# FFN stage: rounding passes moved from VectorE to ScalarE, part of the elementwise products and subtractions moved to GpSimd, with new semaphores

A Trainium2 kernel in raw Bass, reviewed for correctness before it was run.

## The reference

~~~python
import numpy as np
import jax
import jax.numpy as jnp
def _softmax(x, axis=-1):
    return jax.nn.softmax(x, axis=axis)
def _gelu(x):
    return jax.nn.gelu(x, approximate=True)
def _silu(x):
    return jax.nn.silu(x)
def _sigmoid(x):
    return jax.nn.sigmoid(x)
def _layernorm(x, axis=-1, eps=1e-05):
    m = jnp.mean(x, axis=axis, keepdims=True)
    v = jnp.var(x, axis=axis, keepdims=True)
    return (x - m) / jnp.sqrt(v + eps)
def _scatter_add(tgt, idx, src, axis=0):
    return tgt.at[idx].add(src)
def _segment_sum(src, seg, n):
    return jax.ops.segment_sum(src, seg, n)
kernel_name = 'mk_xattn_ffn_d1_seqx_r4_dea7b6'
def setup_inputs(seed: int=0):
    np.random.seed(seed)
    _w = jnp.asarray
    def _rec_inputs():
        import jax
        import jax.numpy as jnp
        _rk = jax.random.key(seed)
        x = 0.002226 + 0.9996 * jax.random.normal(jax.random.fold_in(_rk, 1), (4, 512, 256), jnp.float32)
        _lenS = 512 - jax.random.randint(jax.random.fold_in(_rk, 7), (4,), 0, max(1, 512 // 4) + 1, jnp.int32)
        _lenS2 = 1024 - jax.random.randint(jax.random.fold_in(_rk, 8), (4,), 0, max(1, 1024 // 4) + 1, jnp.int32)
        _ctx_1024P = jax.random.normal(jax.random.fold_in(_rk, 11), (4, 16, 256), jnp.float32)
        _ctx_1024c = jax.random.dirichlet(jax.random.fold_in(_rk, 511), 0.3 * jnp.ones((16,), jnp.float32), (4, 1024))
        _ctx_1024t = jnp.einsum('bsk,bkd->bsd', _ctx_1024c, _ctx_1024P)
        _ctx_1024t = _ctx_1024t * jax.lax.rsqrt(jnp.mean(jnp.square(_ctx_1024t)) + 1e-12) * 0.953939
        ctx_1024 = -7.10856e-05 + 0.999911 * (_ctx_1024t + 0.3 * jax.random.normal(jax.random.fold_in(_rk, 611), (4, 1024, 256), jnp.float32))
        return (x, ctx_1024)
    x, ctx_1024 = _rec_inputs()
    def _L0_xattn_setup():
        import jax, jax.numpy as jnp
        import numpy as np
        DIM = 256
        HEAD_DIM = 64
        NUM_HEADS = 8
        INNER = HEAD_DIM * NUM_HEADS
        ROT_DIM = HEAD_DIM
        ROPE_BASE = 10000.0
        EPS = 1e-05
        def layer_norm(x, g, b):
            mu = jnp.mean(x, axis=-1, keepdims=True)
            var = jnp.var(x, axis=-1, keepdims=True)
            return (x - mu) * jax.lax.rsqrt(var + EPS) * g + b
        def rope_rotate_k(k):
            n = k.shape[1]
            half = ROT_DIM // 2
            inv_freq = 1.0 / ROPE_BASE ** (jnp.arange(0, ROT_DIM, 2, dtype=jnp.float32) / ROT_DIM)
            theta = jnp.arange(n, dtype=jnp.float32)[:, None] * inv_freq[None, :]
            angles = jnp.concatenate([theta, theta], axis=-1)
            cos = jnp.cos(angles)[None, :, None, :].astype(k.dtype)
            sin = jnp.sin(angles)[None, :, None, :].astype(k.dtype)
            k_rope, k_pass = (k[..., :ROT_DIM], k[..., ROT_DIM:])
            neg_half = jnp.concatenate([-k_rope[..., half:], k_rope[..., :half]], axis=-1)
            k_rope = k_rope * cos + neg_half * sin
            return jnp.concatenate([k_rope, k_pass], axis=-1)
        key = jax.random.key(seed)
        ks = jax.random.split(key, 5)
        b, n, m = (8, 2048, 64)
        s = 1.0 / np.sqrt(DIM)
        return {'x': jax.random.normal(ks[0], (b, n, DIM), jnp.float32), 'latents': jax.random.normal(ks[1], (b, m, DIM), jnp.float32), 'gamma_x': jnp.ones((DIM,), jnp.float32), 'beta_x': jnp.zeros((DIM,), jnp.float32), 'gamma_l': jnp.ones((DIM,), jnp.float32), 'beta_l': jnp.zeros((DIM,), jnp.float32), 'Wq': jax.random.normal(ks[2], (DIM, INNER), jnp.float32) * s, 'Wkv': jax.random.normal(ks[3], (DIM, 2 * INNER), jnp.float32) * s, 'Wo': jax.random.normal(ks[4], (INNER, DIM), jnp.float32) * (1.0 / np.sqrt(INNER))}
    _L0_xattn_all = _L0_xattn_setup()
    _L0_xattn_in = {k: v for k, v in _L0_xattn_all.items() if k in ('gamma_x', 'beta_x', 'gamma_l', 'beta_l', 'Wq', 'Wkv', 'Wo')}
    del _L0_xattn_all
    def _L0_ffn_setup():
        import jax, jax.numpy as jnp
        import numpy as np
        BLOCK = 32
        W_BITS = 4
        ACT_BITS = 16
        def act_qdq(x):
            qmax = 2.0 ** (ACT_BITS - 1) - 1.0
            scale = jnp.maximum(jnp.max(jnp.abs(x)) / qmax, 1e-12)
            return jnp.clip(jnp.round(x / scale), -qmax - 1.0, qmax) * scale
        def fixed_qdq_u16(x):
            scale = 1.0 / 65536.0
            return jnp.clip(jnp.round(x / scale), 0.0, 65535.0) * scale
        def lpbq_dequant(w):
            O, I = w.shape
            qmax = 2.0 ** (W_BITS - 1) - 1.0
            wb = w.reshape(O, I // BLOCK, BLOCK)
            s = jnp.maximum(jnp.max(jnp.abs(wb), axis=-1, keepdims=True) / qmax, 1e-12)
            wq = jnp.clip(jnp.round(wb / s), -qmax - 1.0, qmax) * s
            return wq.reshape(O, I)
        key = jax.random.key(seed)
        k1, k2, k3, k4 = jax.random.split(key, 4)
        B, S, H, I = (2, 1024, 256, 768)
        x = jax.random.normal(k1, (B, S, H), jnp.float32)
        w_gate = jax.random.normal(k2, (I, H), jnp.float32) * 0.02
        w_up = jax.random.normal(k3, (I, H), jnp.float32) * 0.02
        w_down = jax.random.normal(k4, (H, I), jnp.float32) * 0.02
        return {'x': x, 'w_gate': w_gate, 'w_up': w_up, 'w_down': w_down}
    _L0_ffn_all = _L0_ffn_setup()
    _L0_ffn_in = {k: v for k, v in _L0_ffn_all.items() if k in ('w_gate', 'w_up', 'w_down')}
    del _L0_ffn_all
    return {'x': x, 'ctx_1024': ctx_1024, 'L0_xattn_gamma_x': _L0_xattn_in['gamma_x'], 'L0_xattn_beta_x': _L0_xattn_in['beta_x'], 'L0_xattn_gamma_l': _L0_xattn_in['gamma_l'], 'L0_xattn_beta_l': _L0_xattn_in['beta_l'], 'L0_xattn_Wq': _L0_xattn_in['Wq'], 'L0_xattn_Wkv': _L0_xattn_in['Wkv'], 'L0_xattn_Wo': _L0_xattn_in['Wo'], 'L0_ffn_w_gate': _L0_ffn_in['w_gate'], 'L0_ffn_w_up': _L0_ffn_in['w_up'], 'L0_ffn_w_down': _L0_ffn_in['w_down']}
def reference(x, ctx_1024, L0_xattn_gamma_x, L0_xattn_beta_x, L0_xattn_gamma_l, L0_xattn_beta_l, L0_xattn_Wq, L0_xattn_Wkv, L0_xattn_Wo, L0_ffn_w_gate, L0_ffn_w_up, L0_ffn_w_down):
    import jax
    import jax.numpy as jnp
    def _L0_xattn_ref(x, latents, gamma_x, beta_x, gamma_l, beta_l, Wq, Wkv, Wo):
        import jax, jax.numpy as jnp
        import numpy as np
        DIM = 256
        HEAD_DIM = 64
        NUM_HEADS = 8
        INNER = HEAD_DIM * NUM_HEADS
        ROT_DIM = HEAD_DIM
        ROPE_BASE = 10000.0
        EPS = 1e-05
        def layer_norm(x, g, b):
            mu = jnp.mean(x, axis=-1, keepdims=True)
            var = jnp.var(x, axis=-1, keepdims=True)
            return (x - mu) * jax.lax.rsqrt(var + EPS) * g + b
        def rope_rotate_k(k):
            n = k.shape[1]
            half = ROT_DIM // 2
            inv_freq = 1.0 / ROPE_BASE ** (jnp.arange(0, ROT_DIM, 2, dtype=jnp.float32) / ROT_DIM)
            theta = jnp.arange(n, dtype=jnp.float32)[:, None] * inv_freq[None, :]
            angles = jnp.concatenate([theta, theta], axis=-1)
            cos = jnp.cos(angles)[None, :, None, :].astype(k.dtype)
            sin = jnp.sin(angles)[None, :, None, :].astype(k.dtype)
            k_rope, k_pass = (k[..., :ROT_DIM], k[..., ROT_DIM:])
            neg_half = jnp.concatenate([-k_rope[..., half:], k_rope[..., :half]], axis=-1)
            k_rope = k_rope * cos + neg_half * sin
            return jnp.concatenate([k_rope, k_pass], axis=-1)
        b, n, _ = x.shape
        m = latents.shape[1]
        h, d = (NUM_HEADS, HEAD_DIM)
        scale = d ** (-0.5)
        xn = layer_norm(x, gamma_x, beta_x)
        ln = layer_norm(latents, gamma_l, beta_l)
        q = (ln @ Wq).reshape(b, m, h, d)
        kv_x = xn @ Wkv
        k_x, v_x = (kv_x[..., :INNER], kv_x[..., INNER:])
        kv_l = ln @ Wkv
        k_l, v_l = (kv_l[..., :INNER], kv_l[..., INNER:])
        k_x = k_x.reshape(b, n, h, d)
        v_x = v_x.reshape(b, n, h, d)
        k_x = rope_rotate_k(k_x)
        q = jnp.transpose(q, (0, 2, 1, 3)) * scale
        k_x = jnp.transpose(k_x, (0, 2, 1, 3))
        v_x = jnp.transpose(v_x, (0, 2, 1, 3))
        k_l = jnp.transpose(k_l.reshape(b, m, h, d), (0, 2, 1, 3))
        v_l = jnp.transpose(v_l.reshape(b, m, h, d), (0, 2, 1, 3))
        k = jnp.concatenate([k_x, k_l], axis=2)
        v = jnp.concatenate([v_x, v_l], axis=2)
        sim = jnp.einsum('bhid,bhjd->bhij', q, k)
        attn = jax.nn.softmax(sim, axis=-1)
        out = jnp.einsum('bhij,bhjd->bhid', attn, v)
        out = jnp.transpose(out, (0, 2, 1, 3)).reshape(b, m, INNER)
        return out @ Wo
    def _L0_ffn_ref(x, w_gate, w_up, w_down):
        import jax, jax.numpy as jnp
        import numpy as np
        BLOCK = 32
        W_BITS = 4
        ACT_BITS = 16
        def act_qdq(x):
            qmax = 2.0 ** (ACT_BITS - 1) - 1.0
            scale = jnp.maximum(jnp.max(jnp.abs(x)) / qmax, 1e-12)
            return jnp.clip(jnp.round(x / scale), -qmax - 1.0, qmax) * scale
        def fixed_qdq_u16(x):
            scale = 1.0 / 65536.0
            return jnp.clip(jnp.round(x / scale), 0.0, 65535.0) * scale
        def lpbq_dequant(w):
            O, I = w.shape
            qmax = 2.0 ** (W_BITS - 1) - 1.0
            wb = w.reshape(O, I // BLOCK, BLOCK)
            s = jnp.maximum(jnp.max(jnp.abs(wb), axis=-1, keepdims=True) / qmax, 1e-12)
            wq = jnp.clip(jnp.round(wb / s), -qmax - 1.0, qmax) * s
            return wq.reshape(O, I)
        x = act_qdq(x)
        up = act_qdq(x @ lpbq_dequant(w_up).T)
        gate = act_qdq(x @ lpbq_dequant(w_gate).T)
        sig = fixed_qdq_u16(jax.nn.sigmoid(gate))
        gate = act_qdq(gate * sig)
        o = act_qdq(gate * up)
        return o @ lpbq_dequant(w_down).T
    x = x + _L0_xattn_ref(ctx_1024, _layernorm(x, axis=-1), L0_xattn_gamma_x, L0_xattn_beta_x, L0_xattn_gamma_l, L0_xattn_beta_l, L0_xattn_Wq, L0_xattn_Wkv, L0_xattn_Wo)
    x = x + _L0_ffn_ref(_layernorm(x, axis=-1), L0_ffn_w_gate, L0_ffn_w_up, L0_ffn_w_down)
    return x
_drawn_inputs = setup_inputs
def setup_inputs(seed=0):
    import zlib
    import numpy as np
    out = dict(_drawn_inputs(seed))
    spreads = {'L0_xattn_gamma_x': (1.0, 0.2),
     'L0_xattn_beta_x': (0.0, 0.1),
     'L0_xattn_gamma_l': (1.0, 0.6),
     'L0_xattn_beta_l': (0.0, 0.1)}
    factors = {}
    for name, (base, spread) in spreads.items():
        noise = np.random.default_rng([zlib.crc32(name.encode()), seed]).standard_normal(out[name].shape)
        drawn = base * np.exp(spread * noise) if base else spread * noise
        out[name] = jnp.asarray(drawn.astype(out[name].dtype))
    for name, factor in factors.items():
        out[name] = (out[name] * factor).astype(out[name].dtype)
    return out
~~~

## The kernel before

This version passed the check below.

Parts that the change does not touch are left out, as marked.

~~~python
from contextlib import ExitStack
import concourse.bass as bass
from concourse import mybir
F32 = mybir.dt.float32
F32R = mybir.dt.float32r
ALU = mybir.AluOpType
ACT = mybir.ActivationFunctionType
AX = mybir.AxisListType
B, NQ, NC, D = 4, 512, 1024, 256
H, HD = 8, 64
INNER = H * HD
NK = NC + NQ
QT = NQ // 128
KT = NK // 128
PAIRS = H // 2
DK = D // 128
FF = 768
BLK = 32
EPS = 1e-5
SCALE = float(HD) ** -0.5
KC = KT // QT
def slot_jobs(l, last):
# ... lines 23 to 43 left out
FIRST_JOBS = [("LN", g, k) for g in range(3) for k in range(DK)] + [
    ("Q", 0, 0), ("K", 0, 0), ("K", 0, 2), ("K", 0, 1),
    ("V", 0, 0), ("VT", 0, 0), ("V", 0, 1)]
V_WEIGHTS = {(0, 1): 1, (1, 3): 2, (3, 3): 3, (5, 3): 4, (8, 1): 5, (9, 3): 6}
def count_jobs(ls, last):
    return sum(len(k) for l in ls for s in slot_jobs(l, last) for k in s)
JOBS_BEFORE = len(FIRST_JOBS) + count_jobs(range(0, 2), False)
JOBS_BATCH = count_jobs(range(2, 10), False)
assert JOBS_BEFORE % 2 == 0 and JOBS_BATCH % 2 == 0
def build_attention(nc, x, ctx_in, g_x, b_x, g_l, b_l, Wq, Wkv, Wo, cos, sin, eye, x1):
    with ExitStack() as st:
        def sb(name, shape, dt=F32):
            return st.enter_context(nc.sbuf_tensor(name, shape, dt))
        def ps(name, shape):
            return st.enter_context(nc.psum_tensor(name, shape, F32))
        def sem(name):
            return st.enter_context(nc.semaphore(name))
# ... lines 61 to 96 left out
        S = ps("S", [128, NK])
        PT = [ps(f"PT{i}", [128, NQ]) for i in range(2)]
        O = ps("O", [128, NQ])
        J = [ps(f"J{i}", [128, NQ]) for i in range(2)]
# ... lines 101 to 127 left out
        STEPS = 11
# ... lines 129 to 171 left out
        def _(sp):
# ... lines 173 to 245 left out
            def batch_end(b, jobs):
                c = jobs.at - 1
                wait(sp, job_done[c % 2], (c // 2 + 1 + (JOBS_BATCH // 2) * b) if not isinstance(b, int) else c // 2 + 1)
                wait(sp, job_done[(c - 1) % 2], ((c - 1) // 2 + 1 + (JOBS_BATCH // 2) * b) if not isinstance(b, int) else (c - 1) // 2 + 1)
                sp.dma_start(x1[bass.ds(b * QT, QT)].rearrange("t p d -> p t d"), xacc[:, :, :]).then_inc(x1_out, 16)
                if not isinstance(b, int):
# ... lines 252 to 256 left out
        def _(pe):
            def three(out, lh, ll, rh, rl, n=DK):
                steps = [(a, c, k) for k in range(n) for a, c in ((lh, rh), (ll, rh), (lh, rl))]
                for i, (a, c, k) in enumerate(steps):
                    mm = pe.matmul(out, a(k), c(k), start=i == 0, stop=i == len(steps) - 1)
                return mm
            def job(b, l, k, j):
# ... lines 264 to 271 left out
                elif kind in "QKV":
# ... lines 273 to 276 left out
                    grp = {"Q": 1, "K": (2, 3, 1)[i], "V": 3}[kind]
                    wait(pe, xn_done, nb * (3 * DK) + DK * grp)
                    c = NC if kind == "Q" else i * NQ
                    mm = three(out[:, :], lambda k: wh[:, k, w, :], lambda k: wl[:, k, w, :],
# ... lines 281 to 299 left out
            v_bank, v_turn = [0], [0]
            def values(g, c, kt, h, par):
                wait(pe, pl_done, c + 1)
                if kt == 0:
                    wait(pe, os_done, g)
                v = vals[par][:, kt, h, :, :].rearrange("p a d -> p (a d)")
                pe.matmul(O[:, :], v, pth[:, kt % 2, :], start=kt == 0, stop=False)
                pe.matmul(O[:, :], v, ptl[:, kt % 2, :], start=False, stop=kt == KT - 1).then_inc(pv_done, 1)
            def slot(b, l, qt, last, js, jobs):
                if has_scores(l, last):
# ... lines 310 to 321 left out
                def turn(k):
                    if has_tiles(l, last):
                        kt = KC * qt + k
                        wait(pe, pl_done, lin(b, KT * H, KT * pl + kt) - 1)
                        for q in range(QT):
                            mm = pe.transpose(PT[kt % 2][:, q * 128:(q + 1) * 128],
# ... lines 328 to 354 left out
        @block.scalar
        def _(act):
            def split_wqk(pn):
                wait(act, wqk_in, 32 * (pn + 1))
                nc.scalar.activation(wh[:, :, 0:2, :], wraw[:, :, 0:2, :], ACT.Copy).then_inc(wqk_hi, 1)
            def split_wv(pn):
                wait(act, wv_in, 16 * (pn + 1))
                nc.scalar.activation(wh[:, :, 2, :], wraw[:, :, 2, :], ACT.Copy).then_inc(wv_hi, 1)
            def job(b, l, k, j):
                kind, p, i = k
                src = J[j.bank]
                if kind == "LN":
                    nb = b + 1 if l is not None else 0
                    wait(act, job_ready, j.n + 1)
                    g = 1 if p == 0 else 0
                    col = NC if p == 0 else (p - 1) * NQ
                    nc.scalar.activation(xnh[:, i, col:col + NQ], src[:, :], ACT.Identity, scale=gb[:, g, 0, i:i + 1],
                                         bias=gb[:, g, 1, i:i + 1]).then_inc(xn_hi, 1)
                elif kind == "Q" or (kind == "K" and i == 2):
                    wait(act, job_ready, j.n + 1)
                    m = 0 if kind == "Q" else 2
                    wait(act, dealt[0], lin(b, 64 * 2 * PAIRS, 64 * (2 * p + m // 2)))
                    nc.scalar.activation(parts[0][:, 0, :], src[:, :], ACT.Copy,
                                         scale=SCALE if kind == "Q" else 1.0).then_inc(part_hi, 1)
                elif kind == "K":
                    wait(act, job_ready, j.n + 1)
                    wait(act, rot_done, lin(b, 64 * 2 * PAIRS, 64 * (2 * p + i)))
                    nc.scalar.activation(kraw[:, :], src[:, :], ACT.Copy).then_inc(kraw_done, 1)
                elif kind == "V":
                    wait(act, job_ready, j.n + 1)
                    nc.scalar.activation(vt[:, :], src[:, :], ACT.Copy).then_inc(job_done[j.bank], 1)
                elif kind == "VT":
                    wait(act, job_ready, j.n + 1)
                    nc.scalar.activation(vals[p % 2][:, 4 * i:4 * i + 4, :, 0, :],
                                         src[:, :].rearrange("p (k h d) -> p k h d", k=4, h=2), ACT.Copy).then_inc(v_hi, 1)
                elif kind == "RB":
                    wait(act, job_done[j.bank], j.turn + 1)
                    nc.scalar.activation(oh[:, :], osum[:, :], ACT.Copy).then_inc(oh_done, 1)
            def leading(b, c, kt):
                wait(act, t_ready, c + 1)
                wait(act, pv_done, c - 1)
                nc.scalar.activation(pth[:, kt % 2, :], PT[kt % 2][:, :], ACT.Copy).then_inc(ph_done, 1)
            def slot(b, l, qt, last, js, jobs):
                tiles = has_tiles(l, last)
                c0 = KC * qt
                if qt == 0 and l >= 2:
                    h = l % 2
                    wait(act, pv_done, lin(b, KT * H, KT * (l - 1)))
                    nc.scalar.activation(oc[64 * h:64 * h + 64, :], O[64 - 64 * h:128 - 64 * h, :], ACT.Copy).then_inc(oc_done, 1)
                if tiles:
                    leading(b, lin(b, KT * H, KT * (l - 1) + c0), c0)
                    leading(b, lin(b, KT * H, KT * (l - 1) + c0 + 1), c0 + 1)
                if has_scores(l, last):
                    t = lin(b, 4 * H, 4 * l + qt)
                    wait(act, max_done, t + 1)
                    nc.scalar.activation(prob[l % 2][:, qt, :], S[:, :], ACT.Exp, bias=nmax[:, qt:qt + 1],
                                         accum_out=sums[:, l // 2 % 2, qt, l % 2:l % 2 + 1]).then_inc(exp_done, 1)
# ... lines 412 to 421 left out
            def first(jobs):
                wait(act, const_in, 16 * 7)
                split_wqk(0)
                split_wv(0)
                wait(act, wo_in, 16)
                nc.scalar.activation(woh[:, :, :], prob[0][:, 0, 0:PAIRS * D].rearrange("p (k n) -> p k n", k=PAIRS),
                                     ACT.Copy).then_inc(wo_hi, 1)
                for k in FIRST_JOBS:
                    job(0, None, k, jobs.take(0))
                wait(act, wo_done, 1)
                wait(act, job_ready, len(FIRST_JOBS))
                split_wqk(1)
            program(act, slot, first)
        @block.vector
        def _(dve):
# ... lines 437 to 459 left out
            def job(b, l, k, j):
# ... lines 461 to 463 left out
                if kind == "LN":
# ... lines 465 to 469 left out
                    dve.tensor_scalar(fb[:, :], src[:, :], gb[:, g, 0, i:i + 1], gb[:, g, 1, i:i + 1],
                                      ALU.mult, ALU.add).then_inc(done, 1)
                elif kind == "Q":
                    wait(dve, part_hi, lin(b, 2 * PAIRS, 2 * p + 1))
                    dve.scalar_tensor_tensor(parts[0][:, 1, :], src[:, :], SCALE, parts[0][:, 0, :].bitcast(F32),
                                             ALU.mult, ALU.subtract).then_inc(done, 1)
                elif kind == "K" and i == 2:
                    wait(dve, part_hi, lin(b, 2 * PAIRS, 2 * p + 2))
                    dve.tensor_tensor(parts[0][:, 1, :], src[:, :], parts[0][:, 0, :].bitcast(F32),
                                      ALU.subtract).then_inc(done, 1)
                elif kind == "K":
                    wait(dve, kraw_done, lin(b, 2 * PAIRS, 2 * p + i + 1))
                    wait(dve, k_step, lin(b, 4 * 2 * PAIRS, 4 * (2 * p + i)))
                    dve.tensor_tensor(kcos[:, :], src[:, :], cos_s[:, i * NQ:(i + 1) * NQ], ALU.mult).then_inc(done, 1)
                elif kind == "VT":
                    wait(dve, v_hi, lin(b, 3 * PAIRS, 3 * p + i + 1))
                    v = vals[p % 2]
                    dve.tensor_tensor(v[:, 4 * i:4 * i + 4, :, 1, :], src[:, :].rearrange("p (k h d) -> p k h d", k=4, h=2),
                                      v[:, 4 * i:4 * i + 4, :, 0, :].bitcast(F32), ALU.subtract).then_inc(done, 1)
                elif kind == "RB":
                    wait(dve, job_ready, j.n + 1)
                    dve.tensor_tensor(osum[:, :], src[:, :], osum[:, :], ALU.mult).then_inc(done, 1)
                elif kind == "WO":
                    wait(dve, job_ready, j.n + 1)
                    if p == 0:
                        wait(dve, xacc_in, lin(b, 16, 16))
                    dve.tensor_tensor(xacc[:, 2 * i:2 * i + 2, :], src[:, :].rearrange("p (t d) -> p t d", t=2),
                                      xacc[:, 2 * i:2 * i + 2, :], ALU.add).then_inc(done, 1)
            def remainder(b, l, kt):
                wait(dve, ph_done, lin(b, KT * H, KT * (l - 1) + kt) + 1)
                dve.tensor_tensor(ptl[:, kt % 2, :], PT[kt % 2][:, :], pth[:, kt % 2, :].bitcast(F32),
                                  ALU.subtract).then_inc(pl_done, 1)
            def slot(b, l, qt, last, js, jobs):
                if has_scores(l, last):
                    t = lin(b, 4 * H, 4 * l + qt)
                    wait(dve, s_ready, t + 1)
                    dve.tensor_reduce(nmax[:, qt:qt + 1], S[:, :], AX.X, ALU.max, negate=True).then_inc(max_done, 1)
                if qt == 0 and l >= 2:
                    h = l % 2
                    wait(dve, oc_done, lin(b, H, l - 1))
                    dve.tensor_tensor(osum[64 * h:64 * h + 64, :], O[64 * h:64 * h + 64, :], oc[64 * h:64 * h + 64, :],
                                      ALU.add).then_inc(os_done, 1)
                    if h == 1:
                        wait(dve, exp_done, lin(b, 4 * H, 4 * (l - 1)))
# ... lines 514 to 549 left out
        def _(pool):
            def carrier():
                pool.tensor_tensor(carry[:, 1:2], negh, negh, ALU.mult)
            def norm(batch, grp):
# ... lines 554 to 559 left out
                carrier()
                pool.tensor_scalar(ve, var, EPS, None, ALU.add).then_inc(ln_step, 1)
                wait(pool, ln_step, n0 + 1)
                pool.tensor_tensor(r1, ve, negh.to_broadcast([128, QT]), ALU.pow).then_inc(ln_step, 1)
                wait(pool, ln_step, n0 + 2)
                if grp == 0:
                    pool.tensor_tensor(w, r1, r1, ALU.mult).then_inc(ln_step, 1)
                    wait(pool, ln_step, n0 + 3)
                    pool.tensor_tensor(w2, w, var, ALU.mult).then_inc(ln_step, 1)
                    wait(pool, ln_step, n0 + 4)
                    carrier()
                    pool.tensor_scalar(w3, w2, EPS, None, ALU.add).then_inc(ln_step, 1)
                    wait(pool, ln_step, n0 + 5)
                    pool.tensor_tensor(r2, w3, negh.to_broadcast([128, QT]), ALU.pow).then_inc(ln_step, 1)
                    wait(pool, ln_step, n0 + 6)
                    pool.tensor_tensor(w, r1, r2, ALU.mult).then_inc(ln_step, 1)
                wait(pool, ln_step, n0 + (7 if grp == 0 else 2))
            def split_wqk(pn):
                wait(pool, wqk_hi, pn + 1)
                pool.tensor_tensor(wl[:, :, 0:2, :], wraw[:, :, 0:2, :], wh[:, :, 0:2, :].bitcast(F32), ALU.subtract).then_inc(wqk_done, 1)
            def split_wv(pn):
                wait(pool, wv_hi, pn + 1)
                pool.tensor_tensor(wl[:, :, 2, :], wraw[:, :, 2, :], wh[:, :, 2, :].bitcast(F32), ALU.subtract).then_inc(wv_done, 1)
            def job(b, l, k, j):
                kind, p, i = k
                if kind == "LN":
# ... lines 586 to 588 left out
                    pool.tensor_tensor(xnl[:, i, col:col + NQ], fb[:, :], xnh[:, i, col:col + NQ].bitcast(F32),
                                       ALU.subtract).then_inc(xn_done, 1)
                elif kind == "K" and i < 2:
                    n = lin(b, 4 * 2 * PAIRS, 4 * (2 * p + i))
                    wait(pool, rot_done, lin(b, 64 * 2 * PAIRS, 64 * (2 * p + i + 1)))
                    pool.tensor_tensor(rot[:, :], rot[:, :], sin_s[:, i * NQ:(i + 1) * NQ], ALU.mult).then_inc(k_step, 1)
                    wait(pool, k_step, n + 1)
                    wait(pool, job_done[j.bank], j.turn + 1)
                    wait(pool, dealt[1], lin(b, 64 * 2 * PAIRS, 64 * (2 * p + i)))
                    pool.tensor_tensor(parts[1][:, 0, :], kcos[:, :], rot[:, :], ALU.add).then_inc(k_step, 1)
                    wait(pool, k_step, n + 2)
                    pool.tensor_tensor(kcos[:, :], kcos[:, :], rot[:, :], ALU.add).then_inc(k_step, 1)
                    wait(pool, k_step, n + 3)
                    pool.tensor_tensor(parts[1][:, 1, :], kcos[:, :], parts[1][:, 0, :].bitcast(F32), ALU.subtract).then_inc(k_step, 1)
                elif kind == "RB":
                    wait(pool, oh_done, lin(b, PAIRS, p + 1))
                    pool.tensor_tensor(ol[:, :], osum[:, :], oh[:, :].bitcast(F32), ALU.subtract).then_inc(ol_done, 1)
            def slot(b, l, qt, last, js, jobs):
                if qt == 0 and l >= 2 and l % 2 == 1:
# ... lines 608 to 610 left out
                    pool.tensor_tensor(oc[:, :].rearrange("p (a d) -> p a d", d=HD), spread,
                                       one.unsqueeze(2).to_broadcast([128, 2 * QT, HD]), ALU.mult).then_inc(rb_done, 1)
                for ks in js:
                    for k in ks:
# ... lines 615 to 626 left out
            def first(jobs):
# ... lines 628 to 635 left out
                pool.tensor_tensor(wol[:, :, :], prob[0][:, 0, 0:PAIRS * D].rearrange("p (k n) -> p k n", k=PAIRS),
                                   woh[:, :, :].bitcast(F32), ALU.subtract).then_inc(wo_done, 1)
                wait(pool, const_in, 16 * 7)
                for k in FIRST_JOBS:
# ... lines 640 to 644 left out
MAGIC = 1.5 * 2.0 ** 23
QMAX = 32767.0
NT = B * NQ // 128
TOK = B * NQ
OT = FF // 128
NW = 2 * OT * D + DK * FF
def build_ffn(nc, x1, Wg, Wu, Wd, eye, out):
    with ExitStack() as st:
        def sb(name, shape, dt=F32):
            return st.enter_context(nc.sbuf_tensor("f_" + name, shape, dt))
        def sem(name):
            return st.enter_context(nc.semaphore("f_" + name))
# ... lines 657 to 661 left out
        U = sb("U", [128, OT * TOK])
        G = sb("G", [128, OT * TOK])
# ... lines 664 to 670 left out
        mv = sb("mv", [128, NT, 2])
        ve = sb("ve", [128, NT])
        rstd = sb("rstd", [128, NT])
        wsc = sb("wsc", [128, 2, NW // BLK])
        pmax = sb("pmax", [128, 4])
        part = sb("part", [128, 6, 24])
        one = sb("one", [1, 8])
        sc = sb("sc", [128, 8])
        rs = sb("rs", [128, 8])
        tmp = sb("tmp", [128, 8])
        magic = sb("magic", [128, 2])
        bank = [st.enter_context(nc.psum_tensor(f"f_bank{i}", [128, 512], F32)) for i in range(6)]
        mrow = st.enter_context(nc.psum_tensor("f_mrow", [128, 512], F32))
        mcol = st.enter_context(nc.psum_tensor("f_mcol", [128, 512], F32))
        w_in, id_in = sem("w_in"), sem("id_in")
        x_in = [sem(f"x_in{i}") for i in range(4)]
        chain = sem("chain")
        var_done, rstd_step, cst = sem("var_done"), sem("rstd_step"), sem("cst")
        w_done = sem("w_done")
        y_done = sem("y_done")
        job_ready = sem("job_ready")
        hi_done = sem("hi_done")
        full = [sem(f"full{i}") for i in range(6)]
        yt_done = sem("yt_done")
        yq_done = sem("yq_done")
        pmax_done, mrow_done, one_done, mcol_done, sc_done = (sem(n) for n in ("pmax_done", "mrow_done", "one_done", "mcol_done", "sc_done"))
        gu_done = sem("gu_done")
        gq_done, sig_done, gs_done = sem("gq_done"), sem("sig_done"), sem("gs_done")
        uq_done, o_done, oq_done, oparts_done = sem("uq_done"), sem("o_done"), sem("oq_done"), sem("oparts_done")
        res_done, out_done = sem("res_done"), sem("out_done")
        wq = U[:, 0:NW]
        wt = U[:, NW:2 * NW]
        Y = G[:, 0:NT * D]
        WT_J = [("WT", i) for i in range(9)]
        YT_J = [("YT", i) for i in range(DK * TOK // 512)]
        GU_J = [("GU", g, o, n) for g in range(2) for o in range(OT) for n in range(TOK // 512)]
        DN_J = [("DN", i) for i in range(TOK // 256)]
        ALL = WT_J + YT_J + GU_J + DN_J
        index = {k: n for n, k in enumerate(ALL)}
        def bank_of(k):
            return index[k] % 6
        def turn_of(k):
            return index[k] // 6
        Y_, GATE, UP, GS, OO = range(5)
        block = st.enter_context(nc.Block())
        @block.sync
        def _(sp):
            for i, (src, off, n) in enumerate(((Wg, 0, OT * D), (Wu, OT * D, OT * D), (Wd, 2 * OT * D, DK * FF))):
                sp.dma_start(wq[:, off:off + n].rearrange("p (t n) -> p t n", t=src.shape[0] // 128),
                             src.rearrange("(t p) n -> p t n", p=128)).then_inc(w_in, 16)
            for i in range(4):
                sp.dma_start(xs[:, 4 * i:4 * i + 4, :], x1[4 * i:4 * i + 4].rearrange("t p d -> p t d")).then_inc(x_in[i], 16)
            sp.dma_start(ident[:, :], eye).then_inc(id_in, 16)
            for i in range(len(DN_J)):
                sp.wait_ge(res_done, i + 1)
                sp.dma_start(out[2 * i:2 * i + 2].rearrange("t p d -> p t d"), xs[:, 2 * i:2 * i + 2, :]).then_inc(out_done, 16)
            sp.wait_ge(out_done, 16 * len(DN_J))
        @block.tensor
        def _(pe):
            def largest(i):
                pe.wait_ge(pmax_done, i + 1)
                pe.transpose(mrow[0:1, 0:128], pmax[:, 0:1], ident[:, :]).then_inc(mrow_done, 1)
                pe.wait_ge(one_done, i + 1)
                pe.matmul(mcol[:, 0:1], ones[0:1, :], one[0:1, 0:1], start=True, stop=True).then_inc(mcol_done, 1)
            def free(k):
                if k[0] == "DN" and k[1] >= 6:
                    pe.wait_ge(res_done, k[1] - 5)
                elif turn_of(k):
                    pe.wait_ge(full[bank_of(k)], turn_of(k))
                return bank[bank_of(k)]
            pe.wait_ge(id_in, 16)
            pe.wait_ge(cst, 3)
# ... lines 743 to 777 left out
                o = free(k)
                i = k[1]
                pe.wait_ge(oparts_done, i + 1)
                for t in range(2):
                    steps = [(a, c, it) for it in range(OT) for a, c in ((yh, wdh), (yl, wdh), (yh, wdl))]
                    for s, (a, c, it) in enumerate(steps):
                        mm = pe.matmul(o[:, t * D:(t + 1) * D], a[:, i % 2 * 2048 + it * 256 + t * 128:][:, 0:128],
                                       c[:, it * D:(it + 1) * D], start=s == 0, stop=s == len(steps) - 1)
                mm.then_inc(job_ready, 1)
        @block.scalar
        def _(act):
            for k in WT_J:
                act.wait_ge(job_ready, index[k] + 1)
                n = k[1] * 512
                dst = wgh[:, n:n + 512] if n < DK * 2 * FF else wdh[:, n - DK * 2 * FF:][:, 0:512]
                nc.scalar.activation(dst, bank[bank_of(k)][:, :], ACT.Copy).then_inc(hi_done, 1)
            for k in YT_J:
                kt, c = k[1] % DK, k[1] // DK
                act.wait_ge(job_ready, index[k] + 1)
                nc.scalar.activation(yt[:, kt * TOK + c * 512:][:, 0:512], bank[bank_of(k)][:, :], ACT.Copy).then_inc(full[bank_of(k)], 1)
            act.wait_ge(cst, 3)
            def evacuate(k):
                _, g, ot, n = k
                act.wait_ge(job_ready, index[k] + 1)
                if k == ("GU", 0, 0, 0):
                    act.wait_ge(yt_done, 1)
                nc.scalar.activation((G, U)[g][:, ot * TOK + n * 512:][:, 0:512], bank[bank_of(k)][:, :], ACT.Copy).then_inc(full[bank_of(k)], 1)
            for k in GU_J[:len(GU_J) // 2]:
                evacuate(k)
            ups = list(GU_J[len(GU_J) // 2:])
            for k in ups[:8]:
                evacuate(k)
            ups = ups[8:]
            for o in range(OT):
                act.wait_ge(gq_done, o + 1)
                if o >= 2:
                    act.wait_ge(gs_done, o - 1)
                nc.scalar.activation(yt[:, o % 2 * TOK:][:, 0:TOK], G[:, o * TOK:(o + 1) * TOK], ACT.Sigmoid,
                                     scale=sc[:, GATE:GATE + 1]).then_inc(sig_done, 1)
                for k in ups[:4]:
                    evacuate(k)
                ups = ups[4:]
            for k in ups:
                evacuate(k)
            act.wait_ge(sc_done, UP + 1)
            for o in range(OT):
                nc.scalar.activation(U[:, o * TOK:(o + 1) * TOK], U[:, o * TOK:(o + 1) * TOK], ACT.Identity,
                                     scale=rs[:, UP:UP + 1], bias=magic[:, 0:1]).then_inc(uq_done, 1)
            act.wait_ge(sc_done, OO + 1)
            for i in range(len(DN_J)):
                v = G[:, :].rearrange("p (o t) -> p o t", o=OT)[:, :, i * 256:(i + 1) * 256]
                nc.scalar.activation(v, v, ACT.Identity, scale=rs[:, OO:OO + 1], bias=magic[:, 0:1]).then_inc(oq_done, 1)
        @block.gpsimd
        def _(pool):
            pool.memset(negh[:, :], -0.5).then_inc(cst, 1)
            pool.memset(ones[:, :], 1.0).then_inc(cst, 1)
            pool.memset(magic[:, 0:1], MAGIC).then_inc(cst, 1)
            pool.wait_ge(cst, 3)
            pool.wait_ge(var_done, 1)
            pool.tensor_scalar(ve[:, :], mv[:, :, 1], EPS, None, ALU.add).then_inc(rstd_step, 1)
            pool.wait_ge(rstd_step, 1)
            pool.tensor_tensor(rstd[:, :], ve[:, :], negh[:, :], ALU.pow).then_inc(rstd_step, 1)
        @block.vector
        def _(dve):
            steps = [0]
            def link(ins):
                ins.then_inc(chain, 1)
                steps[0] += 1
                dve.wait_ge(chain, steps[0])
            def scale(i, src, factor):
                link(dve.tensor_reduce(one_in, src, AX.X, ALU.max))
                if i:
                    dve.wait_ge(mcol_done, i)
                dve.tensor_copy(pmax[:, 0:1], one_in).then_inc(pmax_done, 1)
                dve.wait_ge(mrow_done, i + 1)
                dve.tensor_reduce(one[0:1, 0:1], mrow[0:1, 0:128], AX.X, ALU.max).then_inc(one_done, 1)
                dve.wait_ge(mcol_done, i + 1)
                if factor is None:
                    link(dve.tensor_scalar(sc[:, i:i + 1], mcol[:, 0:1], 1.0 / QMAX, 1e-12, ALU.mult, ALU.max))
                    dve.reciprocal(rs[:, i:i + 1], sc[:, i:i + 1]).then_inc(sc_done, 1)
                else:
                    link(dve.tensor_scalar(tmp[:, 1:2], mcol[:, 0:1], factor, 1.0 / QMAX, ALU.mult, ALU.mult))
                    link(dve.tensor_scalar(sc[:, i:i + 1], tmp[:, 1:2], 1e-12, None, ALU.max))
                    link(dve.reciprocal(tmp[:, 2:3], sc[:, i:i + 1]))
                    dve.tensor_scalar(rs[:, i:i + 1], tmp[:, 2:3], factor, None, ALU.mult).then_inc(sc_done, 1)
                dve.wait_ge(sc_done, i + 1)
            one_in = tmp[:, 0:1]
            for t in range(NT):
                if t % 4 == 0:
                    dve.wait_ge(x_in[t // 4], 16)
                ins = dve.bn_stats(stat[:, t, :], xs[:, t, :])
            link(ins)
            for t in range(NT):
                ins = dve.bn_aggr(mv[:, t, :], stat[:, t, :])
            ins.then_inc(var_done, 1)
            dve.wait_ge(w_in, 48)
            blocks = wq.rearrange("p (n k) -> p n k", k=BLK)
            tb = wt.rearrange("p (n k) -> p n k", k=BLK)
            link(dve.tensor_reduce(wsc[:, 0, :], blocks, AX.X, ALU.max, apply_absolute_value=True))
            link(dve.tensor_scalar(wsc[:, 0, :], wsc[:, 0, :], 1.0 / 7.0, 1e-12, ALU.mult, ALU.max))
            link(dve.reciprocal(wsc[:, 1, :], wsc[:, 0, :]))
            link(dve.tensor_tensor(tb, blocks, wsc[:, 1, :].unsqueeze(2).to_broadcast([128, NW // BLK, BLK]), ALU.mult))
            link(dve.tensor_scalar(wt, wt, MAGIC, MAGIC, ALU.add, ALU.subtract))
            link(dve.tensor_scalar(wt, wt, -8.0, 7.0, ALU.max, ALU.min))
            dve.tensor_tensor(tb, tb, wsc[:, 0, :].unsqueeze(2).to_broadcast([128, NW // BLK, BLK]), ALU.mult).then_inc(w_done, 1)
            dve.wait_ge(rstd_step, 2)
            dve.wait_ge(var_done, 1)
            for t in range(NT):
                ins = dve.tensor_scalar(Y[:, t * D:(t + 1) * D], xs[:, t, :], mv[:, t, 0:1], rstd[:, t:t + 1],
                                        ALU.subtract, ALU.mult)
                if t % 4 == 3:
                    ins.then_inc(y_done, 1)
            for k in WT_J:
                dve.wait_ge(hi_done, k[1] + 1)
                n = k[1] * 512
                hi, lo = (wgh[:, n:n + 512], wgl[:, n:n + 512]) if n < DK * 2 * FF else \
                    (wdh[:, n - DK * 2 * FF:][:, 0:512], wdl[:, n - DK * 2 * FF:][:, 0:512])
                dve.tensor_tensor(lo, bank[bank_of(k)][:, :], hi.bitcast(F32), ALU.subtract).then_inc(full[bank_of(k)], 1)
            dve.wait_ge(y_done, 4)
            link(dve.tensor_reduce(part[:, Y_, 0:1], Y, AX.X, ALU.max, apply_absolute_value=True))
            scale(Y_, part[:, Y_, 0:1], None)
            for k in YT_J:
                dve.wait_ge(full[bank_of(k)], turn_of(k) + 1)
            for c in range(TOK // 512):
                for kt in range(DK):
                    v = slice(kt * TOK + c * 512, kt * TOK + c * 512 + 512)
                    link(dve.tensor_scalar(yt[:, v], yt[:, v], rs[:, Y_:Y_ + 1], MAGIC, ALU.mult, ALU.add))
                    link(dve.tensor_scalar(yh[:, v], yt[:, v], MAGIC, None, ALU.subtract))
                    dve.scalar_tensor_tensor(yl[:, v], yt[:, v], MAGIC, yh[:, v].bitcast(F32), ALU.subtract, ALU.subtract).then_inc(yq_done, 1)
            dve.memset(tmp[:, 4:5], 0.0).then_inc(yt_done, 1)
            def chunk_max(k):
                _, g, ot, n = k
                dve.wait_ge(full[bank_of(k)], turn_of(k) + 1)
                return dve.tensor_reduce(part[:, 1 + g, ot * 4 + n:ot * 4 + n + 1], (G, U)[g][:, ot * TOK + n * 512:][:, 0:512],
                                         AX.X, ALU.max, apply_absolute_value=True)
            half = len(GU_J) // 2
            for k in GU_J[:half]:
                ins = chunk_max(k)
            link(ins)
            scale(GATE, part[:, 1, :], sc[:, Y_:Y_ + 1])
            ups = list(GU_J[half:])
            def gate_product(o):
                g = G[:, o * TOK:(o + 1) * TOK]
                sg = yt[:, o % 2 * TOK:][:, 0:TOK]
                dve.wait_ge(sig_done, o + 1)
                link(dve.tensor_scalar(sg, sg, 65536.0, MAGIC, ALU.mult, ALU.add))
                link(dve.tensor_scalar(sg, sg, MAGIC, 65535.0, ALU.subtract, ALU.min))
                dve.tensor_tensor(g, g, sg, ALU.mult).then_inc(gs_done, 1)
                dve.wait_ge(gs_done, o + 1)
                return dve.tensor_reduce(part[:, 3, o:o + 1], g, AX.X, ALU.max, apply_absolute_value=True)
            for o in range(OT):
                g = G[:, o * TOK:(o + 1) * TOK]
                link(dve.tensor_scalar(g, g, rs[:, GATE:GATE + 1], MAGIC, ALU.mult, ALU.add))
                dve.tensor_scalar(g, g, MAGIC, None, ALU.subtract).then_inc(gq_done, 1)
                for k in ups[:4]:
                    chunk_max(k)
                ups = ups[4:]
                if o:
                    gate_product(o - 1)
            link(gate_product(OT - 1))
            scale(UP, part[:, 2, :], sc[:, Y_:Y_ + 1])
            link(dve.tensor_scalar(tmp[:, 3:4], sc[:, GATE:GATE + 1], 1.0 / 65536.0, None, ALU.mult))
            scale(GS, part[:, 3, 0:OT], tmp[:, 3:4])
            for o in range(OT):
                g, u = G[:, o * TOK:(o + 1) * TOK], U[:, o * TOK:(o + 1) * TOK]
                dve.wait_ge(uq_done, o + 1)
                link(dve.tensor_scalar(u, u, MAGIC, None, ALU.subtract))
                link(dve.tensor_scalar(g, g, rs[:, GS:GS + 1], MAGIC, ALU.mult, ALU.add))
                link(dve.scalar_tensor_tensor(g, g, MAGIC, u, ALU.subtract, ALU.mult))
                ins = dve.tensor_reduce(part[:, 4, o:o + 1], g, AX.X, ALU.max, apply_absolute_value=True)
            link(ins)
            link(dve.tensor_scalar(tmp[:, 3:4], sc[:, GS:GS + 1], sc[:, UP:UP + 1], None, ALU.mult))
            scale(OO, part[:, 4, 0:OT], tmp[:, 3:4])
            def residual(k):
                i = k[1]
                dve.wait_ge(job_ready, index[k] + 1)
                xv = xs[:, 2 * i:2 * i + 2, :]
                dve.scalar_tensor_tensor(xv, bank[bank_of(k)][:, :].rearrange("p (t d) -> p t d", t=2), sc[:, OO:OO + 1], xv,
                                         ALU.mult, ALU.add).then_inc(res_done, 1)
            for i in range(len(DN_J)):
                v = G[:, :].rearrange("p (o t) -> p o t", o=OT)[:, :, i * 256:(i + 1) * 256]
                h, lo = (a[:, i % 2 * 2048:][:, 0:OT * 256].rearrange("p (o t) -> p o t", o=OT) for a in (yh, yl))
                dve.wait_ge(oq_done, i + 1)
                if i >= 2:
                    dve.wait_ge(job_ready, index[DN_J[i - 2]] + 1)
                link(dve.tensor_scalar(h, v, MAGIC, None, ALU.subtract))
                dve.scalar_tensor_tensor(lo, v, MAGIC, h.bitcast(F32), ALU.subtract, ALU.subtract).then_inc(oparts_done, 1)
                if i >= 1:
                    residual(DN_J[i - 1])
            residual(DN_J[-1])
_INS = ["x", "ctx_1024", "L0_xattn_gamma_x", "L0_xattn_beta_x", "L0_xattn_gamma_l", "L0_xattn_beta_l",
        "L0_xattn_Wq", "L0_xattn_Wkv", "L0_xattn_Wo", "L0_ffn_w_gate", "L0_ffn_w_up", "L0_ffn_w_down"]
def kernel(**inputs):
    import numpy as np
    import concourse.bacc as _bacc
# ... lines 973 to 978 left out
    arrays["in_cos"] = np.tile(np.cos(theta), (4, 1)).astype(np.float32)
    arrays["in_sin"] = np.concatenate([-np.sin(theta), np.sin(theta)] * 2, 0).astype(np.float32)
    arrays["in_eye"] = np.eye(128, dtype=np.float32)
    ap = {n: nc.dram_tensor(n, a.shape, F32, kind="ExternalInput").ap() for n, a in arrays.items()}
    out = nc.dram_tensor("out", (B, NQ, D), F32, kind="ExternalOutput").ap()
    x1 = nc.dram_tensor("x1", (NT, 128, D), F32, kind="Internal").ap()
# ... lines 985 to 993 left out
~~~

## The change

The change takes load off VectorE in the quantised FFN. The multiply-and-add-MAGIC half of each rounding (Y, gate, sigmoid, gated product) moves to ScalarE as `ACT.Identity` with a scale and the `magic` bias, through a helper `rounded`. GpSimd takes the gate×sigmoid products of row tiles 1 and 3 and the MAGIC subtraction of up tiles 1, 3 and 5. New counters (`ym_done`, `gm_done`, `sm_done`, `sq_done`, two `gs_done`, `gsm_done`, `ui_done`) order the three engines. The loops are staggered so that the work on one tile overlaps that on its neighbours.

~~~diff
--- before.py
+++ after.py
@@ -694,9 +694,12 @@
         yt_done = sem("yt_done")
         yq_done = sem("yq_done")
         pmax_done, mrow_done, one_done, mcol_done, sc_done = (sem(n) for n in ("pmax_done", "mrow_done", "one_done", "mcol_done", "sc_done"))
         gu_done = sem("gu_done")
-        gq_done, sig_done, gs_done = sem("gq_done"), sem("sig_done"), sem("gs_done")
+        ym_done, gm_done, gq_done = sem("ym_done"), sem("gm_done"), sem("gq_done")
+        sig_done, sm_done, sq_done = sem("sig_done"), sem("sm_done"), sem("sq_done")
+        gs_done = [sem(f"gs_done{i}") for i in range(2)]
+        gsm_done, ui_done = sem("gsm_done"), sem("ui_done")
         uq_done, o_done, oq_done, oparts_done = sem("uq_done"), sem("o_done"), sem("oq_done"), sem("oparts_done")
         res_done, out_done = sem("res_done"), sem("out_done")
         wq = U[:, 0:NW]
         wt = U[:, NW:2 * NW]
@@ -711,8 +714,9 @@
             return index[k] % 6
         def turn_of(k):
             return index[k] // 6
         Y_, GATE, UP, GS, OO = range(5)
+        POOL_PRODUCTS, POOL_UPS = (1, 3), (1, 3, 5)
         block = st.enter_context(nc.Block())
         @block.sync
         def _(sp):
             for i, (src, off, n) in enumerate(((Wg, 0, OT * D), (Wu, OT * D, OT * D), (Wd, 2 * OT * D, DK * FF))):
@@ -801,29 +805,40 @@
                 act.wait_ge(job_ready, index[k] + 1)
                 if k == ("GU", 0, 0, 0):
                     act.wait_ge(yt_done, 1)
                 nc.scalar.activation((G, U)[g][:, ot * TOK + n * 512:][:, 0:512], bank[bank_of(k)][:, :], ACT.Copy).then_inc(full[bank_of(k)], 1)
-            for k in GU_J[:len(GU_J) // 2]:
+            def rounded(v, scale):
+                return nc.scalar.activation(v, v, ACT.Identity, scale=scale, bias=magic[:, 0:1])
+            act.wait_ge(sc_done, Y_ + 1)
+            for c in range(TOK // 512):
+                for kt in range(DK):
+                    rounded(yt[:, kt * TOK + c * 512:][:, 0:512], rs[:, Y_:Y_ + 1]).then_inc(ym_done, 1)
+            gates, ups = GU_J[:len(GU_J) // 2], GU_J[len(GU_J) // 2:]
+            for k in gates:
                 evacuate(k)
-            ups = list(GU_J[len(GU_J) // 2:])
-            for k in ups[:8]:
-                evacuate(k)
-            ups = ups[8:]
+            act.wait_ge(sc_done, GATE + 1)
+            for o in range(2):
+                rounded(G[:, o * TOK:(o + 1) * TOK], rs[:, GATE:GATE + 1]).then_inc(gm_done, 1)
+                for k in ups[4 * o:4 * o + 4]:
+                    evacuate(k)
             for o in range(OT):
                 act.wait_ge(gq_done, o + 1)
                 if o >= 2:
-                    act.wait_ge(gs_done, o - 1)
+                    act.wait_ge(gs_done[o % 2], o // 2)
                 nc.scalar.activation(yt[:, o % 2 * TOK:][:, 0:TOK], G[:, o * TOK:(o + 1) * TOK], ACT.Sigmoid,
                                      scale=sc[:, GATE:GATE + 1]).then_inc(sig_done, 1)
-                for k in ups[:4]:
+                if o + 2 < OT:
+                    rounded(G[:, (o + 2) * TOK:(o + 3) * TOK], rs[:, GATE:GATE + 1]).then_inc(gm_done, 1)
+                act.wait_ge(sig_done, o + 1)
+                rounded(yt[:, o % 2 * TOK:][:, 0:TOK], 65536.0).then_inc(sm_done, 1)
+                for k in ups[4 * o + 8:4 * o + 12]:
                     evacuate(k)
-                ups = ups[4:]
-            for k in ups:
-                evacuate(k)
             act.wait_ge(sc_done, UP + 1)
             for o in range(OT):
-                nc.scalar.activation(U[:, o * TOK:(o + 1) * TOK], U[:, o * TOK:(o + 1) * TOK], ACT.Identity,
-                                     scale=rs[:, UP:UP + 1], bias=magic[:, 0:1]).then_inc(uq_done, 1)
+                rounded(U[:, o * TOK:(o + 1) * TOK], rs[:, UP:UP + 1]).then_inc(uq_done, 1)
+            act.wait_ge(sc_done, GS + 1)
+            for o in range(OT):
+                rounded(G[:, o * TOK:(o + 1) * TOK], rs[:, GS:GS + 1]).then_inc(gsm_done, 1)
             act.wait_ge(sc_done, OO + 1)
             for i in range(len(DN_J)):
                 v = G[:, :].rearrange("p (o t) -> p o t", o=OT)[:, :, i * 256:(i + 1) * 256]
                 nc.scalar.activation(v, v, ACT.Identity, scale=rs[:, OO:OO + 1], bias=magic[:, 0:1]).then_inc(oq_done, 1)
@@ -836,8 +851,16 @@
             pool.wait_ge(var_done, 1)
             pool.tensor_scalar(ve[:, :], mv[:, :, 1], EPS, None, ALU.add).then_inc(rstd_step, 1)
             pool.wait_ge(rstd_step, 1)
             pool.tensor_tensor(rstd[:, :], ve[:, :], negh[:, :], ALU.pow).then_inc(rstd_step, 1)
+            for o in POOL_PRODUCTS:
+                g = G[:, o * TOK:(o + 1) * TOK]
+                pool.wait_ge(sq_done, o + 1)
+                pool.tensor_tensor(g, g, yt[:, o % 2 * TOK:][:, 0:TOK], ALU.mult).then_inc(gs_done[o % 2], 1)
+            for n, o in enumerate(POOL_UPS):
+                u = U[:, o * TOK:(o + 1) * TOK]
+                pool.wait_ge(uq_done, o + 1)
+                pool.tensor_tensor(u, u, magic[:, 0:1].to_broadcast([128, TOK]), ALU.subtract).then_inc(ui_done, 1)
         @block.vector
         def _(dve):
             steps = [0]
             def link(ins):
@@ -900,9 +923,9 @@
                 dve.wait_ge(full[bank_of(k)], turn_of(k) + 1)
             for c in range(TOK // 512):
                 for kt in range(DK):
                     v = slice(kt * TOK + c * 512, kt * TOK + c * 512 + 512)
-                    link(dve.tensor_scalar(yt[:, v], yt[:, v], rs[:, Y_:Y_ + 1], MAGIC, ALU.mult, ALU.add))
+                    dve.wait_ge(ym_done, c * DK + kt + 1)
                     link(dve.tensor_scalar(yh[:, v], yt[:, v], MAGIC, None, ALU.subtract))
                     dve.scalar_tensor_tensor(yl[:, v], yt[:, v], MAGIC, yh[:, v].bitcast(F32), ALU.subtract, ALU.subtract).then_inc(yq_done, 1)
             dve.memset(tmp[:, 4:5], 0.0).then_inc(yt_done, 1)
             def chunk_max(k):
@@ -918,32 +941,41 @@
             ups = list(GU_J[half:])
             def gate_product(o):
                 g = G[:, o * TOK:(o + 1) * TOK]
                 sg = yt[:, o % 2 * TOK:][:, 0:TOK]
-                dve.wait_ge(sig_done, o + 1)
-                link(dve.tensor_scalar(sg, sg, 65536.0, MAGIC, ALU.mult, ALU.add))
-                link(dve.tensor_scalar(sg, sg, MAGIC, 65535.0, ALU.subtract, ALU.min))
-                dve.tensor_tensor(g, g, sg, ALU.mult).then_inc(gs_done, 1)
-                dve.wait_ge(gs_done, o + 1)
-                return dve.tensor_reduce(part[:, 3, o:o + 1], g, AX.X, ALU.max, apply_absolute_value=True)
+                dve.wait_ge(sm_done, o + 1)
+                dve.tensor_scalar(sg, sg, MAGIC + 65535.0, MAGIC, ALU.min, ALU.subtract).then_inc(sq_done, 1)
+                if o not in POOL_PRODUCTS:
+                    dve.wait_ge(sq_done, o + 1)
+                    dve.tensor_tensor(g, g, sg, ALU.mult).then_inc(gs_done[o % 2], 1)
+            def product_max(o):
+                dve.wait_ge(gs_done[o % 2], o // 2 + 1)
+                return dve.tensor_reduce(part[:, 3, o:o + 1], G[:, o * TOK:(o + 1) * TOK], AX.X, ALU.max, apply_absolute_value=True)
             for o in range(OT):
                 g = G[:, o * TOK:(o + 1) * TOK]
-                link(dve.tensor_scalar(g, g, rs[:, GATE:GATE + 1], MAGIC, ALU.mult, ALU.add))
+                dve.wait_ge(gm_done, o + 1)
                 dve.tensor_scalar(g, g, MAGIC, None, ALU.subtract).then_inc(gq_done, 1)
-                for k in ups[:4]:
-                    chunk_max(k)
-                ups = ups[4:]
-                if o:
+                for k in ups[4 * o:4 * o + 4]:
+                    ins = chunk_max(k)
+                if o >= 1:
                     gate_product(o - 1)
-            link(gate_product(OT - 1))
+                if o >= 2:
+                    product_max(o - 2)
+            link(ins)
             scale(UP, part[:, 2, :], sc[:, Y_:Y_ + 1])
+            gate_product(OT - 1)
+            product_max(OT - 2)
+            link(product_max(OT - 1))
             link(dve.tensor_scalar(tmp[:, 3:4], sc[:, GATE:GATE + 1], 1.0 / 65536.0, None, ALU.mult))
             scale(GS, part[:, 3, 0:OT], tmp[:, 3:4])
             for o in range(OT):
                 g, u = G[:, o * TOK:(o + 1) * TOK], U[:, o * TOK:(o + 1) * TOK]
-                dve.wait_ge(uq_done, o + 1)
-                link(dve.tensor_scalar(u, u, MAGIC, None, ALU.subtract))
-                link(dve.tensor_scalar(g, g, rs[:, GS:GS + 1], MAGIC, ALU.mult, ALU.add))
+                if o in POOL_UPS:
+                    dve.wait_ge(ui_done, POOL_UPS.index(o) + 1)
+                else:
+                    dve.wait_ge(uq_done, o + 1)
+                    link(dve.tensor_scalar(u, u, MAGIC, None, ALU.subtract))
+                dve.wait_ge(gsm_done, o + 1)
                 link(dve.scalar_tensor_tensor(g, g, MAGIC, u, ALU.subtract, ALU.mult))
                 ins = dve.tensor_reduce(part[:, 4, o:o + 1], g, AX.X, ALU.max, apply_absolute_value=True)
             link(ins)
             link(dve.tensor_scalar(tmp[:, 3:4], sc[:, GS:GS + 1], sc[:, UP:UP + 1], None, ALU.mult))
~~~

## The check

The check is the build for the chip, then a run in the instruction-level simulator with its race detector on. The run must end, and the outputs must be finite and agree with the reference within bounds. The ways it can end:

A. it passes
B. a data race: two accesses to the same memory (SBUF, PSUM or DRAM) that nothing orders, a PSUM bank conflict among them
C. a semaphore race: a wait that different increments can meet, or an increment or clear that is not ordered with a wait and can change what the wait sees
D. deadlock or hang: instructions wait on each other for ever, whether the build finds the cycle, the simulator stops, or the run times out
E. NaN or inf turns up in an output or on the way
F. wrong values: finite, but they differ from the reference by more than the check allows
G. a read of memory that was never written or still holds another tile's data, or an access out of bounds
H. the build refuses the kernel: no space, an operand or instruction that the hardware rules do not allow, or a check of the builder such as low-precision accumulation
I. the chip stops the program with an error

## The review, before the run

Sizes: OT=6, TOK=2048, 8 YT jobs (indices 9–16), 24 gate and 24 up jobs, 6 rotating banks.

**`yt` in the Y rounding (least trusted).** ScalarE writes all eight `yt` chunks in the YT loop, each with `.then_inc(full[bank_of(k)], 1)`. It now also reads and rewrites them with `rounded(yt[:, kt * TOK + c * 512:][:, 0:512], ...)`. The only new wait is `act.wait_ge(sc_done, Y_ + 1)`.

That increment comes from `scale(Y_, ...)` on VectorE. VectorE waits on `full` for the YT jobs only after that call, so `sc_done` = 1 says nothing about the evacuations through VectorE.

Through TensorE, assuming `largest(Y_)` follows the YT transposes (those lines are not shown), bank reuse helps only a little. Index 15 waits for `full[3] >= 2`, which is the evacuation of index 9. Index 16 waits for `full[4] >= 2`, the evacuation of index 10. Chunks 0 and 1 are therefore ordered. Chunks 2–7 (indices 11–16) have only ScalarE program order between the write and the in-place read.

Previously VectorE did this rounding after its `full` waits. The rest of the file treats same-engine order as insufficient: `link`, `dve.wait_ge(y_done, 4)`, and the new `act.wait_ge(sig_done, o + 1)` between Sigmoid and `rounded`. The Trainium skill's VectorE page likewise says that a same-engine read after write without a semaphore can be stale. ScalarE needs waits on `full` here.

**Other ScalarE reads of its own output.**
- G under GATE: VectorE's `chunk_max` waits on `full` before `sc_done` = 2. Safe.
- U under UP: all 24 up maxima precede `scale(UP, ...)`. Safe.
- G under GS: `product_max` waits on every `gs_done` before `sc_done` = 4. Safe.
- Sigmoid half: explicit `sig_done` wait. Safe.

**Sigmoid halves of `yt`.** The chain is Sigmoid, `sm_done`, VectorE `sq_done`, then the product on VectorE or GpSimd. The next writer of that half waits for `gs_done[o % 2] >= o // 2`, which counts exactly the earlier products of that parity. Safe.

**`gs_done[1]` has two producers.** GpSimd raises it to 1 and 2 (o=1, 3); VectorE raises it to 3 (o=5). The VectorE product needs `sm_done` = 6, and ScalarE reaches that only after `gs_done[1] >= 2`. The increments are ordered, and no wait can be met by the wrong one.

**Progress.** At VectorE trip o, `gm_done >= o+1` was raised in ScalarE trip o−2 or in the prologue. `gate_product(o-1)` needs ScalarE trip o−1, which needs `gq_done >= o` and a product two tiles back, already issued. Up chunks 4o..4o+3 are evacuated by ScalarE trip o−2. No cycle among these three engines.

One unseen point remains: ScalarE now evacuates no up job before `sc_done` = 2. If TensorE ran more than six up jobs before `largest(GATE)`, it would block. Directly after the gates, or up to six jobs later, is fine.

**GpSimd.** `sq_done >= o+1` covers VectorE's earlier write of G and, through `sm_done`, Sigmoid's read of it. `uq_done` and `ui_done` order U between ScalarE, GpSimd and VectorE. `magic` is memset and waited on through `cst`. There are no PSUM operands.

**`link(ins)` after the loop.** `ins` is the last up `chunk_max`, no longer the last instruction issued. No other `chain` increment lies between it and the wait, so the count is right.

**Numerics.** 65536·sigmoid+MAGIC stays in the binade with unit spacing, and MAGIC+65535 is exact in fp32, so min-then-subtract equals the old subtract-then-min. The ScalarE form was already used for UP and OO.

**Space and banks.** No new tensors, seven more semaphores, and evacuation still releases banks through `full`.

Chances: A 27%, B 58%, C 2%, D 7%, E 1%, F 2%, G 1%, H 1%, I 1%.

Forecast: B

## The result

The version failed with a data race.

~~~text
RaceCondition: Single-core race (core 0)
READ(f_yt) without proper synchronization with prior op WRITE(f_yt) which is Activation instruction #789, but this READ is only synchronized with Activation instructions through #788.
Prior Instruction I-7902 : ACT Activation wait:S[f_job_ready]>=12 out=[dt.float32@f_yt_set+512:[[4096, 128], [1, 512]]] in=[dt.float32@f_bank5_set:[[512, 128], [1, 512]], 0, 1, 0] func=ActivationFunctionType.Copy  update:S[f_full5]++1
Current Instruction I-7917 : ACT Activation out=[dt.float32@f_yt_set+512:[[4096, 128], [1, 512]]] in=[dt.float32@f_yt_set+512:[[4096, 128], [1, 512]], dt.float32@f_magic_set:[[2, 128], [1, 1]], dt.float32@f_rs_set:[[8, 128], [1, 1]], 0] func=ActivationFunctionType.Identity  update:S[f_ym_done]++1
~~~

## The repair

A later version passed the same check. Against the failing version:

~~~diff
--- before.py
+++ after.py
@@ -803,18 +803,20 @@
             def evacuate(k):
                 _, g, ot, n = k
                 act.wait_ge(job_ready, index[k] + 1)
                 if k == ("GU", 0, 0, 0):
                     act.wait_ge(yt_done, 1)
                 nc.scalar.activation((G, U)[g][:, ot * TOK + n * 512:][:, 0:512], bank[bank_of(k)][:, :], ACT.Copy).then_inc(full[bank_of(k)], 1)
             def rounded(v, scale):
                 return nc.scalar.activation(v, v, ACT.Identity, scale=scale, bias=magic[:, 0:1])
             act.wait_ge(sc_done, Y_ + 1)
+            for k in YT_J[-6:]:
+                act.wait_ge(full[bank_of(k)], turn_of(k) + 1)
             for c in range(TOK // 512):
                 for kt in range(DK):
                     rounded(yt[:, kt * TOK + c * 512:][:, 0:512], rs[:, Y_:Y_ + 1]).then_inc(ym_done, 1)
             gates, ups = GU_J[:len(GU_J) // 2], GU_J[len(GU_J) // 2:]
             for k in gates:
                 evacuate(k)
             act.wait_ge(sc_done, GATE + 1)
             for o in range(2):
                 rounded(G[:, o * TOK:(o + 1) * TOK], rs[:, GATE:GATE + 1]).then_inc(gm_done, 1)
~~~

## Why

The race is on `yt`, between two ScalarE instructions. The YT loop evacuates eight jobs from PSUM into `yt`, each with `.then_inc(full[bank_of(k)], 1)`. The added loop then reads and rewrites the same chunks in place: `rounded(yt[:, kt * TOK + c * 512:][:, 0:512], rs[:, Y_:Y_ + 1]).then_inc(ym_done, 1)`. The only wait added before it is `act.wait_ge(sc_done, Y_ + 1)`.

Before the change VectorE did this rounding, after `for k in YT_J: dve.wait_ge(full[bank_of(k)], turn_of(k) + 1)`. Those waits are still there, but the moved pass on ScalarE no longer stands behind them. They also stand after `scale(Y_, ...)`, the call that raises `sc_done`, so `sc_done` carries none of them to ScalarE.

The tool's pair can be counted out.
- The prior instruction waits for `f_job_ready` >= 12, so it is index 11, which is YT job 2. That gives kt = 0, c = 1, column 512, bank 11 % 6 = 5, matching `f_yt_set+512` and `f_bank5_set`.
- The reader is the pass at c = 1, kt = 0, the third call of `rounded`.

The first two calls raise no complaint because bank reuse orders their chunks.
- By `free`, index 15 needs `full[3]` >= 2, which is the evacuation of index 9.
- Index 16 needs `full[4]` >= 2, which is the evacuation of index 10.
- ScalarE's own wait for `job_ready` >= 17, before it evacuates index 16, brings both facts back to it.

The next write, index 11, has no such return path. This fits "only synchronized with Activation instructions through #788" against #789. That the unprinted TensorE lines call `free` for YT jobs is inferred from this fit.

The repair adds two lines: `for k in YT_J[-6:]:` and `act.wait_ge(full[bank_of(k)], turn_of(k) + 1)`. They cover indices 11 to 16. Index 11 waits for `full[5]` >= 2; indices 12 to 16 wait for 3 on banks 0 to 4.

Each bank's count consists of the VectorE increments for its WT jobs and the ScalarE increments for its YT jobs, in bank-reuse order. The next increment of any bank would come from a GU evacuation, which ScalarE issues later. Each value can therefore be met only once the intended `yt` write has completed.

This is a cure and does more than silence the check: every in-place read of that loop, and the overwrite with it, now follows a completion signal. All other lines of that hunk are context.

The later version differs only by these two lines and passed. The GpSimd products, the split `gs_done`, the saturating subtraction and the other moved roundings therefore had no part in the failure.

The evidence does not settle whether chunks 3 to 7 would each have been reported. They have the same shape as chunk 2, but the run stopped at the first report.

## On a chip

For chunks 2 to 7 the code gives no completion guarantee between the write and the in-place read, and the Trainium skill's VectorE page reports stale same-engine reads on trn2 without a semaphore, including a ScalarE accumulator output used as the next instruction's scale. Here seven other ScalarE activations lie between each write of a chunk and its read, and that page says one intervening instruction removed the effect in the VectorE cases. Harm is therefore possible in principle but looks unlikely; nothing shown measures this pattern on ScalarE.

## The review in hindsight

The review forecast B and named the right buffer, engine and missing semaphore. The deciding step was to ask what `act.wait_ge(sc_done, Y_ + 1)` proves. It noted that "VectorE waits on `full` for the YT jobs only after that call", then counted bank reuse and found that "Chunks 2–7 (indices 11–16) have only ScalarE program order". The tool reported chunk 2, index 11, the first of that list. Its remedy, "ScalarE needs waits on `full` here", is what the repair does.

One small gap: it made the order of chunks 0 and 1 depend on `largest(Y_)` following the transposes in unprinted lines. Another path gives the same order without that assumption. ScalarE's own `act.wait_ge(job_ready, index[k] + 1)` for index 16 already follows TensorE's wait on `full[4]`. The conclusion does not change.

## What to carry to other kernels

When a pass moves from one engine to another, list the waits that stood before it on the old engine and check that each is repeated, or implied, on the new one. If the new engine also produced the data, the checker still wants a wait that covers the producing instruction, or an explicit drain: here an in-place ScalarE read after a ScalarE write was reported. Check also where a borrowed semaphore is raised, since `sc_done` came before the waits that would have made it useful. Bank rotation can order the first few chunks by accident, so count every chunk.
